# A change to a kernel

A Trainium2 kernel in Tile for eight cores. Each change is traced through the code before it is run; then its result is given, and at the end why.

## The inputs

From the reference program:

~~~python
kernel_name = 'mk_flamingo_gated_d2_seqx_r8_683344'
~~~

The reference program's inputs, by name, type and shape, before any split over the cores:

~~~text
x: bfloat16 [8, 128, 256]
ctx_1024: bfloat16 [8, 128, 128]
fside_BxSx2_0: bfloat16 [8, 128, 2]
g_xattn: bfloat16 [2]
g_ffn: bfloat16 [2]
L0_xattn_Wq: bfloat16 [256, 2048]
L0_xattn_Wk: bfloat16 [128, 2048]
L0_xattn_Wv: bfloat16 [128, 2048]
L0_xattn_Wo: bfloat16 [2048, 256]
L0_xattn_gq: bfloat16 [128]
L0_xattn_gk: bfloat16 [128]
L0_ffn_W_up: bfloat16 [1024, 256]
L0_ffn_W_gate: bfloat16 [1024, 256]
L0_ffn_W_down: bfloat16 [256, 1024]
L1_xattn_Wq: bfloat16 [256, 256]
L1_xattn_Wkv: bfloat16 [128, 512]
L1_xattn_Wout: bfloat16 [256, 256]
L1_xattn_bout: bfloat16 [256]
L1_ffn_gate_w: bfloat16 [8, 256]
L1_ffn_w_gate: bfloat16 [8, 256, 176]
L1_ffn_w_up: bfloat16 [8, 256, 176]
L1_ffn_w_down: bfloat16 [8, 176, 256]
~~~

## The kernel

This version passes the check below.

~~~python
import math
from contextlib import ExitStack
import numpy as np
from concourse import mybir
F32 = mybir.dt.float32
BF = mybir.dt.bfloat16
H16 = mybir.dt.float16
A = mybir.AluOpType
ACT = mybir.ActivationFunctionType
AX = mybir.AxisListType
_ALL = ("core_a", "core_b", "hbm")
GROUPS = [list(range(8))]
def input_shard_spec():
    return {
        "x": (_ALL, None, None),
        "ctx_1024": (_ALL, None, None),
        "fside_BxSx2_0": (_ALL, None, None),
        "L0_ffn_W_up": (_ALL, None),
        "L0_ffn_W_gate": (_ALL, None),
        "L0_ffn_W_down": (None, _ALL),
    }
def _tables():
    p = np.arange(128)
    ident = np.eye(128, dtype=np.float32)
    one = np.ones((128, 16), np.float32)
    mask = np.zeros((128, 32), np.float32)
    for h in range(32):
        i, j = h // 12, h % 12
        mask[8 * j : 8 * j + 8, h] = 1.0
        mask[96 + j if i < 2 else (64 + j if j < 4 else 92 + j), h] = 1.0
    esel = np.zeros((128, 1408), np.float32)
    for e in range(8):
        esel[e, e * 176 : (e + 1) * 176] = 1.0
    t16 = np.concatenate([ident, one, mask], 1).astype(np.float16)
    return t16, esel.astype(np.float16)
HOP = {"PE": 0.06, "ACT": 0.15, "DVE": 0.13, "POOL": 0.1, "NET": 0.0}
CROSS = 0.19
SLACK = 0.0
EPS = 0.3
class Plan:
    POOLS = {"b": 6, "c": 1}
    def __init__(self):
        self.ops = []
    def __call__(self, eng, dur, f, *deps, ready=0.0, new=None, use=()):
        users = set(use) | ({new} if new else set())
        self.ops.append([eng, dur, f, [d for d in deps if d is not None], ready, new, users])
        return len(self.ops) - 1
    def lag(self, a, b):
        return HOP[self.ops[b][0]] if self.ops[a][0] == self.ops[b][0] else CROSS
    def run(self):
        ops, n = self.ops, len(self.ops)
        after = [[] for _ in ops]
        for i, o in enumerate(ops):
            for d in o[3]:
                after[d].append(i)
        rank = [0.0] * n
        for i in range(n - 1, -1, -1):
            rank[i] = ops[i][1] + (SLACK if ops[i][0] == "NET" else 0.0) + max([self.lag(i, j) + rank[j] for j in after[i]], default=0.0)
        users = {}
        for i, o in enumerate(ops):
            for k in o[6]:
                users.setdefault(k, []).append(i)
        end, free, left = {}, {}, set(range(n))
        taken = {k: [] for k in self.POOLS}
        def start(i):
            eng, _, _, deps, ready, new, _ = ops[i]
            if any(d not in end for d in deps):
                return None
            t = max([ready, free.get(eng, 0.0)] + [end[d] + self.lag(d, i) for d in deps])
            if new:
                pool = "c" if new[:2] == "c:" else "b"
                if len(taken[pool]) >= self.POOLS[pool]:
                    old = users[taken[pool][-self.POOLS[pool]]]
                    if any(u not in end for u in old):
                        return None
                    t = max([t] + [end[u] + CROSS for u in old])
            return t
        while left:
            cand = {}
            for i in left:
                t = start(i)
                if t is not None:
                    cand.setdefault(ops[i][0], []).append((-rank[i], i, t))
            best = None
            for c in cand.values():
                pick, limit = None, 1e9
                for _, i, t in sorted(c):
                    if t + ops[i][1] <= limit + EPS:
                        if pick is None or t < pick[0] - 1e-9:
                            pick = (t, i)
                        limit = min(limit, t)
                if best is None or pick[0] < best[0]:
                    best = pick
            t, i = best
            left.discard(i)
            end[i] = t + ops[i][1]
            if ops[i][0] != "NET":
                free[ops[i][0]] = end[i]
            if ops[i][5]:
                taken["c" if ops[i][5][:2] == "c:" else "b"].append(ops[i][5])
            if ops[i][2] is not None:
                ops[i][2]()
def kernel(tc, ins, outs):
    nc = tc.nc
    out = outs[0]
    t16_np, te_np = _tables()
    d16 = nc.inline_tensor(t16_np, name="tab_half")
    de = nc.inline_tensor(te_np, name="tab_experts")
    V, S, G, PE = nc.vector, nc.scalar, nc.gpsimd, nc.tensor
    with (
        tc.sbuf_pool(name="sb", bufs=1) as sb,
        tc.sbuf_pool(name="wk", bufs=4) as wk,
        tc.psum_pool(name="pb", bufs=6) as pb,
        tc.psum_pool(name="pt", bufs=1) as pt,
        tc.psum_pool(name="py", bufs=1) as py,
        tc.manual_schedule(),
        ExitStack() as stack,
    ):
        def P(shape=(128, 512), dt=F32):
            return pb.tile(list(shape), dt, name="bank", tag="bank")
        shelf = pt.tile([128, 512], F32, name="shelf")
        cols = shelf[:, 0:64]
        def SM(w, dt=F32):
            v = shelf[:, 64:192]
            return v[:, :w] if dt == F32 else v.bitcast(dt)[:, :w]
        def J(ap):
            return ap.rearrange("p (j t) -> p j t", t=128)
        def sbt(shape, dt, name):
            return sb.tile(shape, dt, name=name)
        xb = sbt([128, 256], BF, "xb")
        ctx = sbt([128, 128], BF, "ctx")
        t16 = sbt([128, 176], H16, "t16")
        esel = sbt([128, 1408], H16, "esel")
        pos = sbt([128, 2], BF, "pos")
        gqk = sbt([128, 2], F32, "gqk")
        gates = sbt([128, 4], F32, "gates")
        wsh = sbt([128, 3, 256], BF, "wsh")
        wq = [sbt([128, 2, 512], BF, f"wq{c}") for c in range(4)]
        wk_ = [sbt([128, 512], BF, f"wk{c}") for c in range(4)]
        wv = [sbt([128, 512], BF, f"wv{c}") for c in range(4)]
        wo = [sbt([128, 4, 256], BF, f"wo{c}") for c in range(4)]
        def load_k(eng, c):
            eng.dma_start(out=wk_[c][:], in_=ins["L0_xattn_Wk"][:, c * 512 : (c + 1) * 512])
        def load_q(eng, c):
            eng.dma_start(out=wq[c][:], in_=ins["L0_xattn_Wq"][:, c * 512 : (c + 1) * 512].rearrange("(a p) n -> p a n", p=128))
        def load_v(eng, c):
            eng.dma_start(out=wv[c][:], in_=ins["L0_xattn_Wv"][:, c * 512 : (c + 1) * 512])
        nc.sync.dma_start(out=xb[:], in_=ins["x"][0])
        nc.scalar.dma_start(out=pos[:], in_=ins["fside_BxSx2_0"][0])
        G.dma_start(out=ctx[:], in_=ins["ctx_1024"][0])
        nc.sync.dma_start(out=t16[:], in_=d16[:, :])
        load_q(nc.scalar, 0)
        load_k(nc.sync, 0)
        G.dma_start(out=gates[:, 0:2], in_=ins["g_xattn"].rearrange("(o n) -> o n", o=1).to_broadcast([128, 2]))
        G.dma_start(out=gates[:, 2:4], in_=ins["g_ffn"].rearrange("(o n) -> o n", o=1).to_broadcast([128, 2]))
        nc.sync.dma_start(out=wsh[:, 0, :], in_=ins["L0_ffn_W_up"][:, :])
        nc.sync.dma_start(out=wsh[:, 1, :], in_=ins["L0_ffn_W_gate"][:, :])
        nc.sync.dma_start(
            out=wsh[:, 2, :].rearrange("p (a e) -> p a e", a=2),
            in_=ins["L0_ffn_W_down"].rearrange("(a p) e -> p a e", p=128),
        )
        load_v(nc.sync, 0)
        w1kv = sbt([128, 512], BF, "w1kv")
        nc.sync.dma_start(out=w1kv[:], in_=ins["L1_xattn_Wkv"][:, :])
        for c in range(1, 4):
            load_k(nc.sync, c)
            load_q(nc.sync, c)
            load_v(nc.sync, c)
        for c in range(4):
            nc.sync.dma_start(out=wo[c][:], in_=ins["L0_xattn_Wo"][c * 512 : (c + 1) * 512, :].rearrange("(a p) n -> p a n", p=128))
        w1q = sbt([128, 2, 256], BF, "w1q")
        w1o = sbt([128, 2, 256], BF, "w1o")
        bo = sbt([128, 256], BF, "bo")
        gw = sbt([128, 256], BF, "gw")
        mg = sbt([128, 2, 1408], BF, "mg")
        mu = sbt([128, 2, 1408], BF, "mu")
        md = sbt([128, 11, 256], BF, "md")
        nc.sync.dma_start(out=w1q[:], in_=ins["L1_xattn_Wq"].rearrange("(a p) n -> p a n", p=128))
        nc.sync.dma_start(out=w1o[:], in_=ins["L1_xattn_Wout"].rearrange("(a p) n -> p a n", p=128))
        nc.sync.dma_start(out=bo[:], in_=ins["L1_xattn_bout"].rearrange("(o n) -> o n", o=1).to_broadcast([128, 256]))
        V.memset(gw[:], 0.0)
        nc.sync.dma_start(out=gw[0:8, :], in_=ins["L1_ffn_gate_w"][:, :])
        nc.sync.dma_start(out=esel[:], in_=de[:, :])
        def load_experts():
            for a in range(2):
                for t, k in ((mg, "L1_ffn_w_gate"), (mu, "L1_ffn_w_up")):
                    nc.sync.dma_start(
                        out=t[:, a, :].rearrange("p (e f) -> p e f", e=8),
                        in_=ins[k][:, a * 128 : (a + 1) * 128, :].rearrange("e p f -> p e f"),
                    )
            nc.sync.dma_start(out=md[:], in_=ins["L1_ffn_w_down"].rearrange("e f d -> (e f) d").rearrange("(a p) d -> p a d", p=128))
        KR = (4.0, 6.6, 8.2, 9.8)
        QR = (4.3, 7.4, 9.0, 10.6)
        VR = (5.8, 7.8, 9.4, 11.0)
        OR = (11.8, 12.6, 13.4, 14.2)
        ident = t16[:, 0:128]
        ones = t16[:, 128:129]
        mask = t16[:, 144:176]
        def spread(col):
            return col.to_broadcast([128, 128])
        cst = sbt([128, 2], F32, "cst")
        onesf = sbt([128, 128], F32, "onesf")
        v1 = sbt([128, 32, 9], H16, "v1")
        wte = sbt([128, 128], H16, "wte")
        warm = sbt([128, 512], H16, "warm")
        freq = sbt([128, 2, 2, 2, 2], F32, "freq")
        phase = sbt([128, 16], F32, "phase")
        V.memset(warm[:], 0.0)
        V.memset(cst[:, 0:1], 1e-5)
        V.memset(cst[:, 1:2], -0.5)
        V.memset(phase[:, 0:8], 0.25)
        V.memset(phase[:, 8:16], 0.0)
        for i, f in enumerate((1.0, 0.01)):
            f = f / (2 * math.pi)
            V.memset(freq[:, 0, :, i, :], f)
            for w in range(2):
                V.memset(freq[:, 1, :, i, w : w + 1], f if w else -f)
        V.memset(onesf[:], 1.0)
        V.memset(v1[:], 1.0)
        V.memset(wte[:], 0.0)
        eps, mhalf = cst[:, 0:1], cst[:, 1:2]
        table = S.preload_act_table_set
        part = sbt([128, 3], F32, "part")
        allp = sbt([128, 8, 3], F32, "allp")
        tern = sbt([128, 768], BF, "tern")
        allw = sbt([128, 8, 768], BF, "allw")
        fin = sbt([128, 256], BF, "fin")
        every = sbt([128, 8, 256], BF, "every")
        cc = stack.enter_context(tc.collective(replica_groups=GROUPS, shared_outs=[allp[:], allw[:], every[:]], sems=6))
        def send(k, dst, src):
            inc = cc.remote_dma_broadcast_einops(dst, src, remote_sem=cc.sems[k], repeat="R p f -> S p R f")
            cc.wait_inc(cc.sems[k], inc, acquire=[dst])
        def heat(n):
            w = P()
            for _ in range(n):
                PE.matmul(w[:], lhsT=warm[:, 0:128], rhs=warm[:], start=True, stop=True)
        op = Plan()
        def hot(n, dep, name):
            op("PE", 0.263 * n, lambda: heat(n), dep, new=name)
        D = {}
        def layernorm(tag, xin, dep, pow_=False):
            st, ag, ve = sbt([128, 6], F32, f"st{tag}"), sbt([128, 2], F32, f"ag{tag}"), sbt([128, 2], F32, f"ve{tag}")
            xh, xT = sbt([128, 256], H16, f"xh{tag}"), sbt([128, 2, 128], H16, f"xT{tag}")
            r = ve[:, 1:2]
            h = op("DVE", 0.335, lambda: V.bn_stats(out=st[:], in_=xin), dep, ready=2.3)
            h = op("DVE", 0.075, lambda: V.bn_aggr(out=ag[:], in_=st[:]), h)
            if pow_:
                h = op("DVE", 0.07, lambda: V.tensor_scalar(out=ve[:, 0:1], in0=ag[:, 1:2], scalar1=1e-5, scalar2=None, op0=A.add), h)
                h = op("POOL", 0.5, lambda: G.tensor_tensor(out=r, in0=ve[:, 0:1], in1=mhalf, op=A.pow), h)
            else:
                h = op("ACT", 0.15, lambda: S.activation(ve[:, 0:1], ag[:, 1:2], ACT.Ln, bias=eps), h)
                h = op("ACT", 0.1, lambda: S.activation(r, ve[:, 0:1], ACT.Exp, scale=-0.5), h)
            rs = h
            h = op("DVE", 0.3, lambda: V.tensor_scalar(out=xh[:], in0=xin, scalar1=ag[:, 0:1], scalar2=r, op0=A.subtract, op1=A.mult), h)
            return to_cols(xh, xT, h), xT, rs, (ag[:, 0:1], r)
        def to_cols(src, dst, dep):
            d = {}
            key = f"c:T{dep}"
            def tr():
                d["t"] = SM(256, H16)
                for a in range(2):
                    PE.transpose(d["t"][:, a * 128 : (a + 1) * 128], src[:, a * 128 : (a + 1) * 128], ident)
            h = op("PE", 0.13, tr, dep, new=key)
            return op("DVE", 0.2, lambda: V.tensor_copy(dst[:], J(d["t"])), h, use=[key])
        table("silu_and_others")
        heat(6)
        ctxT = sbt([128, 128], BF, "ctxT")
        g = sbt([128, 1], F32, "g")
        turn = sbt([128, 16], F32, "turn")
        near = sbt([128, 16], F32, "near")
        csn = sbt([128, 16], H16, "csn")
        csr = sbt([128, 2, 16, 8], H16, "csr")
        CS = sbt([128, 2, 128], H16, "CS")
        tg = sbt([128, 4], F32, "tg")
        hf = sbt([128, 1], F32, "hf")
        def ctx_T():
            D["ctx"] = SM(128)
            PE.matmul(D["ctx"], lhsT=ctx[:], rhs=ident, start=True, stop=True)
        h_ctx = op("PE", 0.06, ctx_T, ready=3.5, new="c:ctx")
        h_ctx = op("DVE", 0.2, lambda: V.tensor_copy(ctxT[:], D["ctx"]), h_ctx, use=["c:ctx"])
        MAGIC = 12582912.0
        def angle(p):
            v = lambda t: t[:].rearrange("p (a c d) -> p a c d", a=2, c=2)[:, :, p, :]
            f = freq[:].rearrange("p a c i w -> p a c (i w)")[:, :, p, :]
            V.scalar_tensor_tensor(out=v(turn), in0=f, scalar=posf[:, p : p + 1], in1=v(phase), op0=A.mult, op1=A.add)
        posf = sbt([128, 2], F32, "posf")
        h = op("DVE", 0.07, lambda: V.tensor_copy(posf[:], pos[:]), ready=2.5)
        h = op("DVE", 0.2, lambda: (angle(0), angle(1)), h)
        h = op("DVE", 0.08, lambda: V.tensor_scalar(out=near[:], in0=turn[:], scalar1=MAGIC, scalar2=MAGIC, op0=A.add, op1=A.subtract), h)
        h = op("DVE", 0.07, lambda: V.tensor_tensor(out=turn[:], in0=turn[:], in1=near[:], op=A.subtract), h)
        h_sin = op("ACT", 0.11, lambda: S.activation(csn[:], turn[:], ACT.Sin, scale=6.283185), h, ready=3.0)
        h_t1 = op("ACT", 1.28, lambda: table("natural_log_exp_and_others"), h_sin)
        h = op("POOL", 0.15, lambda: G.tensor_scalar(out=tg[:], in0=gates[:], scalar1=30.0, scalar2=None, op0=A.min), ready=5.5)
        h = op("ACT", 0.1, lambda: S.activation(tg[:], tg[:], ACT.Exp, scale=2.0), h, h_t1)
        h = op("DVE", 0.07, lambda: V.tensor_scalar(out=tg[:], in0=tg[:], scalar1=1.0, scalar2=None, op0=A.add), h)
        h = op("DVE", 0.09, lambda: V.reciprocal(tg[:], tg[:]), h)
        h_tg = op("DVE", 0.07, lambda: V.tensor_scalar(out=tg[:], in0=tg[:], scalar1=-2.0, scalar2=1.0, op0=A.mult, op1=A.add), h)
        h_csr = op("POOL", 0.34, lambda: G.tensor_copy(csr[:], csn[:].rearrange("p (i d) -> p i d", i=2).unsqueeze(2).to_broadcast([128, 2, 16, 8])), h_sin)
        op("POOL", 0.18, lambda: G.tensor_scalar(out=hf[:], in0=tg[:, 3:4], scalar1=0.5, scalar2=None, op0=A.mult), h_tg)
        h_x, xT0, h_r, _ = layernorm(0, xb[:], None, pow_=True)
        def load_g():
            G.dma_start(out=gqk[:, 0:1], in_=ins["L0_xattn_gq"].rearrange("(p o) -> p o", o=1))
            G.dma_start(out=gqk[:, 1:2], in_=ins["L0_xattn_gk"].rearrange("(p o) -> p o", o=1))
        h = op("POOL", 1.1, load_g, h_r)
        h = op("NET", 2.0, None, h)
        h_g = op("POOL", 0.15, lambda: G.tensor_tensor(out=g[:], in0=gqk[:, 0:1], in1=gqk[:, 1:2], op=A.mult), h)
        INV = 1.0 / math.sqrt(128.0)
        D["y0"] = py.tile([128, 256], F32, name="y")
        def l0_chunk(c, prev):
            d = {}
            b = lambda k: f"{k}{c}"
            def w16(k):
                d[k] = wk.tile([128, 4, 128], H16, name=k)
                return d[k]
            def mm4(k, f):
                def run():
                    d[k] = P()
                    for j in range(4):
                        f(d[k][:, j * 128 : (j + 1) * 128], j)
                return run
            def rms(k):
                o = c * 12 + (0 if k == "k" else 4)
                def ssq():
                    for j in range(4):
                        PE.matmul(cols[:, o + j : o + j + 1], lhsT=d["s" + k][:, j, :], rhs=ones, start=True, stop=True)
                def ln():
                    d["l" + k] = wk.tile([128, 4], F32, name="l" + k)
                    S.activation(d["l" + k][:], cols[:, o : o + 4], ACT.Ln, scale=1.0 / 128.0, bias=eps)
                def ex():
                    d["c" + k] = wk.tile([128, 4], H16, name="c" + k)
                    S.activation(d["c" + k][:], d["l" + k][:], ACT.Exp, scale=-0.5)
                return ssq, ln, ex
            def side(k, mm, dur, dep, ready, sq_eng):
                h = op("PE", dur, mm, dep, ready=ready, new=b(k + "p"))
                h = op("ACT", 0.478, lambda: S.activation(w16(k + "r")[:], J(d[k + "p"][:]), ACT.Copy), h, h_t1, use=[b(k + "p")])
                eng, t = (V, 0.335) if sq_eng == "DVE" else (G, 1.1)
                h_raw = h
                h = op(sq_eng, t, lambda: eng.tensor_tensor(out=w16("s" + k)[:], in0=d[k + "r"][:], in1=d[k + "r"][:], op=A.mult), h)
                ssq, ln, ex = rms(k)
                h = op("PE", 0.12, ssq, h, new="c:" + b("ss" + k))
                h = op("ACT", 0.15, ln, h, use=["c:" + b("ss" + k)])
                h = op("ACT", 0.1, ex, h)
                h = op("PE", 0.264, mm4("R" + k, lambda o, j: PE.matmul(o, lhsT=spread(d["c" + k][:, j : j + 1]), rhs=ident, start=True, stop=True)), h, new=b("R" + k))
                if k == "k":
                    return op("DVE", 0.663, lambda: V.scalar_tensor_tensor(out=w16("kh")[:], in0=d["kr"][:], scalar=g[:], in1=J(d["Rk"][:]), op0=A.mult, op1=A.mult), h, h_raw, h_g, use=[b("Rk")])
                return op("DVE", 0.602, lambda: V.tensor_tensor(out=w16("qh")[:], in0=d["qr"][:], in1=J(d["Rq"][:]), op=A.mult), h, h_raw, use=[b("Rq")])
            def kmm(o, j):
                PE.matmul(o, lhsT=wk_[c][:, j * 128 : (j + 1) * 128], rhs=ctxT[:], start=True, stop=True)
            def qmm(o, j):
                for a in range(2):
                    PE.matmul(o, lhsT=wq[c][:, a, j * 128 : (j + 1) * 128], rhs=xT0[:, a, :], start=(a == 0), stop=(a == 1))
            h_k = side("k", mm4("kp", kmm), 0.264, h_ctx, KR[c], "POOL")
            h_q = side("q", mm4("qp", qmm), 0.53, h_x, QR[c], "DVE" if c == 0 else "POOL")
            def scoresT(o, j):
                PE.matmul(o, lhsT=d["kh"][:, j, :], rhs=d["qh"][:, j, :], start=(j == 0), stop=False, skip_group_check=True)
            def rowmax():
                d["m"] = wk.tile([128, 4], H16, name="mx")
                V.tensor_reduce(out=d["m"][:], in_=J(d["sc"][:]), axis=AX.X, op=A.max, negate=True)
            def submax():
                for j in range(4):
                    PE.matmul(d["st"][:, j * 128 : (j + 1) * 128], lhsT=spread(d["m"][:, j : j + 1]), rhs=ident, start=False, stop=(j == 3), skip_group_check=True)
            h_s = op("PE", 0.264, mm4("sc", lambda o, j: PE.matmul(o, lhsT=d["qh"][:, j, :], rhs=d["kh"][:, j, :], start=True, stop=True)), h_k, h_q, new=b("sc"))
            h_m = op("DVE", 0.6, rowmax, h_s, use=[b("sc")])
            h_t = op("PE", 0.264, mm4("st", scoresT), h_s, new=b("st"))
            h = op("PE", 0.264, submax, h_m, h_t, use=[b("st")])
            h_e = op("ACT", 0.478, lambda: S.activation(w16("pT")[:], J(d["st"][:]), ACT.Exp, scale=INV), h, use=[b("st")])
            def vmm():
                d["vp"] = P()
                PE.matmul(d["vp"][:], lhsT=ctxT[:], rhs=wv[c][:], start=True, stop=True)
            h = op("PE", 0.264, vmm, h_ctx, ready=VR[c], new=b("vp"))
            h_v = op("ACT", 0.478, lambda: S.activation(w16("vt")[:], J(d["vp"][:]), ACT.Copy), h, use=[b("vp")])
            o = c * 12 + 8
            def sums():
                for j in range(4):
                    PE.matmul(cols[:, o + j : o + j + 1], lhsT=d["pT"][:, j, :], rhs=ones, start=True, stop=True)
            def recip():
                d["ri"] = wk.tile([128, 4], H16, name="ri")
                with nc.allow_low_precision("fp16 row scale"):
                    V.reciprocal(d["ri"][:], cols[:, o : o + 4])
            h = op("PE", 0.12, sums, h_e, new="c:" + b("sm"))
            h = op("DVE", 0.09, recip, h, use=["c:" + b("sm")])
            h_a = op("PE", 0.264, mm4("op", lambda o_, j: PE.matmul(o_, lhsT=d["vt"][:, j, :], rhs=d["pT"][:, j, :], start=True, stop=True)), h_e, h_v, new=b("op"))
            h_o = op("ACT", 0.478, lambda: S.activation(w16("or")[:], J(d["op"][:]), ACT.Copy), h_a, use=[b("op")])
            h = op("PE", 0.264, mm4("rs", lambda o_, j: PE.matmul(o_, lhsT=spread(d["ri"][:, j : j + 1]), rhs=ident, start=True, stop=True)), h, h_a, new=b("rs"))
            h = op("DVE", 0.602, lambda: V.tensor_tensor(out=w16("on")[:], in0=d["or"][:], in1=J(d["rs"][:]), op=A.mult), h, h_o, use=[b("rs")])
            def wout():
                for j in range(4):
                    PE.matmul(D["y0"][:], lhsT=d["on"][:, j, :], rhs=wo[c][:, j, :], start=(c == 0 and j == 0), stop=(c == 3 and j == 3))
            return op("PE", 0.53, wout, h, prev, ready=OR[c]), h_e, h_o
        h_y, l0_act = None, []
        for c in range(4):
            h_y, h_e, h_o = l0_chunk(c, h_y)
            l0_act += [h_e, h_o]
        tot = sbt([128, 3], F32, "tot")
        scl = sbt([128, 3], F32, "scl")
        thr = sbt([128, 6], F32, "thr")
        gt = sbt([128, 3, 256], BF, "gt")
        lt = sbt([128, 3, 256], BF, "lt")
        neg = sbt([128, 3, 256], BF, "neg")
        nsu = sbt([128, 1], F32, "nsu")
        fs = sbt([128, 1], F32, "fs")
        h = op("DVE", 0.87, lambda: V.tensor_reduce(out=part[:], in_=wsh[:], axis=AX.X, op=A.add, apply_absolute_value=True), ready=5.8)
        h = op("POOL", 0.1, lambda: send(0, allp[:], part[:]), h)
        h = op("NET", 2.6, None, h)
        h = op("DVE", 0.1, lambda: V.tensor_reduce(out=tot[:], in_=allp[:].rearrange("p r f -> p f r"), axis=AX.X, op=A.add), h)
        h = op("PE", 0.45, lambda: PE.matmul(cols[:, 48:51], lhsT=onesf[:], rhs=tot[:], start=True, stop=True), h, new="c:tot")
        h = op("DVE", 0.07, lambda: V.tensor_scalar(out=scl[:], in0=cols[:, 48:51], scalar1=1.0 / (1024 * 256), scalar2=1e-8, op0=A.mult, op1=A.add), h, use=["c:tot"])
        h_scl = h
        h1 = op("DVE", 0.07, lambda: V.tensor_scalar(out=thr[:, 0:3], in0=scl[:], scalar1=0.5, scalar2=None, op0=A.mult), h)
        h2 = op("DVE", 0.07, lambda: V.tensor_scalar(out=thr[:, 3:6], in0=scl[:], scalar1=-0.5, scalar2=None, op0=A.mult), h)
        h_nsu = op("POOL", 0.18, lambda: G.tensor_scalar(out=nsu[:], in0=scl[:, 0:1], scalar1=-1.0, scalar2=None, op0=A.mult), h_scl)
        h = op("POOL", 0.15, lambda: G.tensor_tensor(out=fs[:], in0=scl[:, 1:2], in1=scl[:, 2:3], op=A.mult), h_scl)
        h_fs = op("POOL", 0.15, lambda: G.tensor_tensor(out=fs[:], in0=fs[:], in1=tg[:, 2:3], op=A.mult), h, h_tg)
        hs = []
        for i in range(3):
            a_ = op("DVE", 0.196, lambda i=i: V.tensor_scalar(out=gt[:, i, :], in0=wsh[:, i, :], scalar1=thr[:, i : i + 1], scalar2=None, op0=A.is_gt), h1)
            b_ = op("DVE", 0.196, lambda i=i: V.tensor_scalar(out=lt[:, i, :], in0=wsh[:, i, :], scalar1=thr[:, 3 + i : 4 + i], scalar2=None, op0=A.is_lt), h2)
            hs += [a_, b_]
        hn = [
            op("POOL", 0.62, lambda i=i: G.tensor_tensor(out=neg[:, i, :], in0=lt[:, i, :], in1=gt[:, i, :], op=A.subtract), hs[2 * i], hs[2 * i + 1])
            for i in range(3)
        ]
        def tern_T():
            D["tp"] = P((128, 768), BF)
            for i in range(6):
                PE.transpose(D["tp"][:, i * 128 : (i + 1) * 128], neg[:, i // 2, (i % 2) * 128 : (i % 2 + 1) * 128], identb[:])
        identb = sbt([128, 128], BF, "identb")
        h_idb = op("POOL", 0.3, lambda: G.tensor_copy(identb[:], ident), ready=3.2)
        h = op("PE", 0.4, tern_T, *hn, h_idb, new="tp")
        h = op("DVE", 0.465, lambda: V.tensor_copy(tern[:], D["tp"][:]), h, use=["tp"])
        def hold():
            for t in (mg, mu):
                G.memset(t[0:1, :, 0:1], 0.0)
        h = op("POOL", 0.1, lambda: send(1, allw[:], tern[:]), h)
        op("SP", 1.0, load_experts, op("POOL", 0.06, hold, h))
        h_w = op("NET", 5.6, None, h)
        w1qs = sbt([128, 2, 256], BF, "w1qs")
        w1ks = sbt([128, 256], BF, "w1ks")
        k1 = sbt([128, 3, 128], H16, "k1")
        q1 = sbt([128, 3, 128], H16, "q1")
        kbd = sbt([128, 32, 128], H16, "kbd")
        peak = [sbt([128, 128], H16, f"peak{i}") for i in range(4)]
        V.memset(k1[:], 1.0)
        V.memset(q1[:], 0.0)
        for t in peak:
            V.memset(t[:], 0.0)
        ROWS = (96, 96, 64)
        gwT = sbt([128, 2, 128], BF, "gwT")
        gsum = sbt([128, 8], F32, "gsum")
        def rot():
            D["cs"] = P((128, 256))
            for i in range(2):
                PE.matmul(D["cs"][:, i * 128 : (i + 1) * 128], lhsT=csr[:, i].rearrange("p n d -> p (n d)"), rhs=ident, start=True, stop=True)
        LATE = 6.0
        h = op("PE", 0.11, rot, h_csr, ready=LATE, new="cs")
        h_CS = op("DVE", 0.33, lambda: V.tensor_copy(CS[:], J(D["cs"][:])), h, use=["cs"])
        def swap(dst, src, i):
            G.tensor_copy(dst.rearrange("p (n w) -> p n w", w=2)[:, :, i : i + 1], src.rearrange("p (n w) -> p n w", w=2)[:, :, 1 - i : 2 - i])
        hk, hq = [], []
        for i in range(2):
            hk.append(op("POOL", 0.24, lambda i=i: swap(w1ks[:], w1kv[:, 0:256], i), ready=6.5))
            hq.append(op("POOL", 0.38, lambda i=i: swap(w1qs[:].rearrange("p a n -> p (a n)"), w1q[:].rearrange("p a n -> p (a n)"), i), ready=15.5))
        def rope(name, i):
            n, o = ROWS[i], (i % 2) * 256
            D["rt", name, i] = tmp = wk.tile([128, 2, 128], H16, name="rt")
            V.tensor_tensor(out=tmp[:n], in0=D[name, i // 2][:n, o : o + 256].rearrange("p (s t) -> p s t", s=2), in1=CS[:n], op=A.mult)
        def rope2(name, i, dst):
            n, tmp = ROWS[i], D["rt", name, i]
            V.tensor_tensor(out=dst[:n, i, :], in0=tmp[:n, 0, :], in1=tmp[:n, 1, :], op=A.add)
        def k1_mm(i):
            if i != 1:
                D["k1p", i // 2] = P((128, 512 if i == 0 else 256))
            for s_, w in ((0, w1kv), (1, w1ks)):
                o = (i % 2) * 256 + s_ * 128
                PE.matmul(D["k1p", i // 2][: ROWS[i], o : o + 128], lhsT=w[:, i * 96 : i * 96 + ROWS[i]], rhs=ctxT[:], start=True, stop=True)
        h_bd = []
        h = None
        for i in range(3):
            h = op("PE", 0.132, lambda i=i: k1_mm(i), h_ctx, h, h_CS, *hk, new=None if i == 1 else f"k1p{i // 2}", use=[f"k1p{i // 2}"])
            h1 = op("DVE", 0.33, lambda i=i: rope("k1p", i), h, h_CS, use=[f"k1p{i // 2}"])
            h1 = op("DVE", 0.13, lambda i=i: rope2("k1p", i, k1), h1)
            for gi in range(3 * i, min(3 * i + 3, 8)):
                h_bd.append(op(
                    "POOL", 1.0,
                    lambda i=i, gi=gi: G.tensor_tensor(
                        out=kbd[:, gi * 4 : gi * 4 + 4, :],
                        in0=k1[:, i, :].unsqueeze(1).to_broadcast([128, 4, 128]),
                        in1=mask[:, gi * 4 : gi * 4 + 4].unsqueeze(2).to_broadcast([128, 4, 128]),
                        op=A.mult,
                    ), h1,
                ))
        def v1_mm():
            D["v1p"] = P((128, 256))
            PE.matmul(D["v1p"][:], lhsT=ctxT[:], rhs=w1kv[:, 256:512], start=True, stop=True)
        h = op("PE", 0.11, v1_mm, h_ctx, ready=8.0, new="v1p")
        h_v1 = op("ACT", 0.27, lambda: S.activation(v1[:, :, 0:8], D["v1p"][:].rearrange("p (h d) -> p h d", h=32), ACT.Copy), h, use=["v1p"])
        l0_act.append(h_v1)
        x1 = sbt([128, 256], F32, "x1")
        h_x1 = op("DVE", 0.4, lambda: V.scalar_tensor_tensor(out=x1[:], in0=D["y0"][:], scalar=tg[:, 0:1], in1=xb[:], op0=A.mult, op1=A.add), h_y)
        hot(8, h_y, "heat1")
        h_x, xT1, h_r, _ = layernorm(1, x1[:], h_x1)
        h_t2 = op("ACT", 1.28, lambda: table("silu_and_others"), h_r, *l0_act)
        def gw_T():
            D["gwp"] = P((128, 256))
            for a in range(2):
                PE.matmul(D["gwp"][:, a * 128 : (a + 1) * 128], lhsT=gw[:, a * 128 : (a + 1) * 128], rhs=ident, start=True, stop=True)
        def gw_sum():
            D["gws"] = P((128, 8))
            for a in range(2):
                PE.matmul(D["gws"][:], lhsT=ones[:].to_broadcast([128, 128]), rhs=gwT[:, a, 0:8], start=(a == 0), stop=(a == 1))
        h = op("PE", 0.13, gw_T, h_x, new="gwp")
        h_gw = op("DVE", 0.33, lambda: V.tensor_copy(gwT[:], J(D["gwp"][:])), h, use=["gwp"])
        h = op("PE", 0.06, gw_sum, h_gw, new="gws")
        h_gs = op("DVE", 0.07, lambda: V.tensor_scalar(out=gsum[:], in0=D["gws"][:], scalar1=-1.0, scalar2=None, op0=A.mult), h, use=["gws"])
        def y1_new():
            D["y1"] = py.tile([128, 256], F32, name="y")
        ffn = {}
        def up_mm(i, c):
            def run():
                ffn[i, c] = P()
                for j in range(4):
                    for a in range(2):
                        PE.matmul(ffn[i, c][:, j * 128 : (j + 1) * 128], lhsT=allw[:, c * 4 + j, i * 256 + a * 128 : i * 256 + (a + 1) * 128], rhs=xT1[:, a, :], start=(a == 0), stop=(a == 1))
            return op("PE", 0.53, run, h_x, h_w, new=f"ffn{i}{c}")
        su = [sbt([128, 4, 128], H16, f"su{c}") for c in range(2)]
        hd = [sbt([128, 4, 128], H16, f"hd{c}") for c in range(2)]
        hu_ = [up_mm(0, 0), up_mm(0, 1)]
        hg_ = [up_mm(1, 0), up_mm(1, 1)]
        h_y = None
        hsu = []
        for c in range(2):
            h1 = op("ACT", 0.571, lambda c=c: S.activation(su[c][:], J(ffn[0, c][:]), ACT.Silu, scale=nsu[:]), hu_[c], h_t2, h_nsu, use=[f"ffn0{c}"])
            hsu.append(h1)
            h2 = op("DVE", 0.602, lambda c=c: V.tensor_tensor(out=hd[c][:], in0=su[c][:], in1=J(ffn[1, c][:]), op=A.mult), h1, hg_[c], use=[f"ffn1{c}"])
            def down(c=c):
                if c == 0:
                    y1_new()
                for j in range(4):
                    PE.matmul(D["y1"][:], lhsT=hd[c][:, j, :], rhs=allw[:, c * 4 + j, 512:768], start=(c == 0 and j == 0), stop=(c == 1 and j == 3))
            h_y = op("PE", 0.53, down, h2, h_y, h_x1)
        x2 = sbt([128, 256], F32, "x2")
        h_x2 = op("DVE", 0.4, lambda: V.scalar_tensor_tensor(out=x2[:], in0=D["y1"][:], scalar=fs[:], in1=x1[:], op0=A.mult, op1=A.add), h_y, h_fs)
        h_t3 = op("ACT", 1.28, lambda: table("natural_log_exp_and_others"), *hsu)
        hot(8, h_y, "heat2")
        h_x, xT2, h_r, _ = layernorm(2, x2[:], h_x2)
        hot(1, h_x - 1, "heat3")
        op.ops[h_r - 1][3].append(h_t3)
        def q1_mm(i):
            if i != 1:
                D["q1p", i // 2] = P((128, 512 if i == 0 else 256))
            for s_, w in ((0, w1q), (1, w1qs)):
                o = (i % 2) * 256 + s_ * 128
                for b in range(2):
                    PE.matmul(D["q1p", i // 2][: ROWS[i], o : o + 128], lhsT=w[:, b, i * 96 : i * 96 + ROWS[i]], rhs=xT2[:, b, :], start=(b == 0), stop=(b == 1))
        h, h_q1 = h_x, []
        for i in range(3):
            h = op("PE", 0.264, lambda i=i: q1_mm(i), h, h_CS, *hq, new=None if i == 1 else f"q1p{i // 2}", use=[f"q1p{i // 2}"])
            h1 = op("DVE", 0.33, lambda i=i: rope("q1p", i), h, h_CS, use=[f"q1p{i // 2}"])
            h_q1.append(op("DVE", 0.13, lambda i=i: rope2("q1p", i, q1), h1))
        INV8 = 1.0 / math.sqrt(8.0)
        o1 = sbt([128, 256], H16, "o1")
        hot(3, h, "heat4")
        def slot(gi):
            return (gi // 3, gi // 3, 96 + 4 * (gi % 3)) if gi < 6 else (2, gi - 4, (64, 96)[gi - 6])
        def l1_scores(gi):
            i, m, o = slot(gi)
            def scores():
                if gi == 0:
                    D["o1", 0] = py.tile([128, 144], F32, name="y")[:]
                    D["o1", 1] = shelf[:, 64:208]
                D["sc", gi] = P()
                n = ROWS[i]
                PE.matmul(D["sc", gi][:], lhsT=q1[:n, i, :], rhs=kbd[:n, gi * 4 : gi * 4 + 4, :].rearrange("p j t -> p (j t)"), start=True, stop=True)
            def rowmax():
                V.tensor_reduce(out=peak[m][:, o : o + 4], in_=J(D["sc", gi][:]), axis=AX.X, op=A.max, negate=True)
            h = op("PE", 0.264, scores, h_q1[i], h_bd[gi], h_x2, new=f"Lsc{gi}")
            return op("DVE", 0.6, rowmax, h, use=[f"Lsc{gi}"])
        def l1_rows(m, rows, deps, readers):
            i, key = min(m, 2), f"c:pk{deps[0]}"
            def tr():
                D["pk", m] = SM(128, H16)
                PE.transpose(D["pk", m], peak[m][:], ident)
            h = op("PE", 0.066, tr, *deps, new=key)
            return op("ACT", 0.16, lambda: S.activation(q1[rows, i, :], D["pk", m][rows, :], ACT.Copy), h, *readers, use=[key])
        def l1_group(gi, dep):
            i, m, o = slot(gi)
            n = (108, 108, 68, 100)[m] if gi else 100
            def scoresT():
                D["st", gi] = P()
                for j in range(4):
                    PE.matmul(D["st", gi][:, j * 128 : (j + 1) * 128], lhsT=kbd[:n, gi * 4 + j, :], rhs=q1[:n, i, :], start=True, stop=True)
            def expo():
                D["pT", gi] = wk.tile([128, 4, 128], H16, name="p1T")
                S.activation(D["pT", gi][:], J(D["st", gi][:]), ACT.Exp, scale=INV8)
            def av():
                for j in range(4):
                    h = gi * 4 + j
                    PE.matmul(D["o1", gi // 4][:, h % 16 * 9 : (h % 16 + 1) * 9], lhsT=D["pT", gi][:, j, :], rhs=v1[:, h, :], start=True, stop=True)
            h = op("PE", 0.264, scoresT, dep, new=f"Lst{gi}")
            last_st[0] = h
            h_e = op("ACT", 0.478, expo, h, use=[f"Lst{gi}"])
            key = {"new": "c:o1"} if gi == 4 else {"use": ["c:o1"]} if gi > 4 else {}
            return op("PE", 0.12, av, h_e, h_v1, hav[-1] if hav else None, **key), h_e
        last_st = [None]
        h_m = [l1_scores(gi) for gi in range(8)]
        hav, hex_ = [], []
        for m, rows, gs in ((0, slice(96, 108), (0,)), (0, slice(96, 108), (1, 2)), (1, slice(96, 108), (3, 4, 5)), (2, slice(64, 68), (6,)), (3, slice(96, 100), (7,))):
            h = l1_rows(m, rows, [h_m[gi] for gi in gs], last_st if gs[0] == 1 else [])
            for gi in gs:
                a_, e_ = l1_group(gi, h)
                hav.append(a_)
                hex_.append(e_)
        r1 = sbt([128, 32, 1], F32, "r1")
        o1T = sbt([128, 2, 128], H16, "o1T")
        h_y = None
        def o1_T(a):
            D[("oT", a)] = P((128, 128), H16)
            PE.transpose(D[("oT", a)][:], o1[:, a * 128 : (a + 1) * 128], ident)
        def w1_out(a):
            if a == 0:
                D["y2"] = P((128, 256))
                PE.matmul(D["y2"][:], lhsT=ident, rhs=bo[:], start=True, stop=False)
            PE.matmul(D["y2"][:], lhsT=o1T[:, a, :], rhs=w1o[:, a, :], start=False, stop=(a == 1))
        for a in range(2):
            hh = slice(a * 16, (a + 1) * 16)
            v = lambda a=a: D["o1", a].rearrange("p (h e) -> p h e", e=9)
            held = ["c:o1"] if a else []
            h = op("DVE", 0.165, lambda hh=hh, v=v: V.reciprocal(r1[:, hh, :], v()[:, :, 8:9]), *hav[a * 4 : a * 4 + 4], use=held)
            h = op("DVE", 0.2, lambda hh=hh, a=a, v=v: V.tensor_tensor(out=o1[:, a * 128 : (a + 1) * 128].rearrange("p (h d) -> p h d", h=16), in0=v()[:, :, 0:8], in1=r1[:, hh, :].to_broadcast([128, 16, 8]), op=A.mult), h, use=held)
            h = op("PE", 0.06, lambda a=a: o1_T(a), h, new=f"oT{a}")
            h = op("DVE", 0.13, lambda a=a: V.tensor_copy(o1T[:, a, :], D[("oT", a)][:]), h, use=[f"oT{a}"])
            h_y = op("PE", 0.2, lambda a=a: w1_out(a), h, h_y, last_st[0], new="y2" if a == 0 else None, use=["y2"])
        x3 = sbt([128, 256], F32, "x3")
        h_x3 = op("DVE", 0.4, lambda: V.scalar_tensor_tensor(out=x3[:], in0=D["y2"][:], scalar=tg[:, 1:2], in1=x2[:], op0=A.mult, op1=A.add), h_y, use=["y2"])
        h_x, xT3, h_r, (m3, r3) = layernorm(3, x3[:], h_x3)
        x3h = sbt([128, 2, 256], H16, "x3h")
        x3T = sbt([128, 4, 128], H16, "x3T")
        lg = sbt([128, 8], F32, "lg")
        top = sbt([128, 8], F32, "top")
        mid = sbt([128, 1], F32, "mid")
        keep = sbt([128, 8], F32, "keep")
        th = sbt([128, 8], F32, "th")
        wT = sbt([128, 128], H16, "wT")
        def x3_T():
            D["x3T"] = P((128, 512), H16)
            for k in range(4):
                PE.transpose(D["x3T"][:, k * 128 : (k + 1) * 128], x3h[:, k // 2, (k % 2) * 128 : (k % 2 + 1) * 128], ident)
        def logits():
            D["lg"] = P((128, 8))
            for k in range(4):
                PE.matmul(D["lg"][:], lhsT=x3T[:, k, :], rhs=gwT[:, k % 2, 0:8], start=(k == 0), stop=(k == 3))
        hot(5, h_y, "heat5")
        h = op("ACT", 0.3, lambda: S.activation(x3h[:, 0, :], x3[:], ACT.Copy), h_x3)
        h = op("DVE", 0.335, lambda: V.tensor_tensor(out=x3h[:, 1, :], in0=x3[:], in1=x3h[:, 0, :], op=A.subtract), h, h_r - 2)
        h = op("PE", 0.27, x3_T, h, new="x3T")
        h = op("DVE", 0.33, lambda: V.tensor_copy(x3T[:], J(D["x3T"][:])), h, use=["x3T"])
        h = op("PE", 0.12, logits, h, h_gw, new="lg")
        h_t4 = op("ACT", 1.28, lambda: table("silu_and_others"), h_r, *hex_)
        h_lg = op("DVE", 0.08, lambda: V.scalar_tensor_tensor(out=lg[:], in0=gsum[:], scalar=m3, in1=D["lg"][:], op0=A.mult, op1=A.add), h, h_gs, use=["lg"])
        h = op("DVE", 0.07, lambda: V.max(top[:], lg[:]), h_lg)
        h_mid = op("DVE", 0.13, lambda: V.tensor_scalar(out=mid[:], in0=top[:, 0:1], scalar1=top[:, 1:2], scalar2=-0.5, op0=A.add, op1=A.mult), h)
        h_mid = op("DVE", 0.1, lambda: V.tensor_tensor(out=mid[:], in0=mid[:], in1=r3, op=A.mult), h_mid, h_r)
        h_keep = op("DVE", 0.13, lambda: V.tensor_scalar(out=keep[:], in0=lg[:], scalar1=top[:, 1:2], scalar2=None, op0=A.is_ge), h)
        h = op("ACT", 0.25, lambda: S.activation(th[:], lg[:], ACT.Tanh, bias=mid[:], scale=r3), h_mid, h_t4)
        h = op("DVE", 0.08, lambda: V.scalar_tensor_tensor(out=wte[:, 0:8], in0=th[:], scalar=1.0, in1=keep[:], op0=A.add, op1=A.mult), h, h_keep)
        def w_T():
            D["wT"] = SM(128, H16)
            PE.transpose(D["wT"], wte[:], ident)
        h = op("PE", 0.06, w_T, h, h_x, new="c:wT")
        h_wT = op("DVE", 0.13, lambda: V.tensor_copy(wT[:], D["wT"]), h, use=["c:wT"])
        NT = (4, 4, 3)
        gu = {}
        def gu_mm(i, c):
            def run():
                gu[i, c] = P()
                for j in range(NT[c]):
                    for a in range(2):
                        f0 = (c * 4 + j) * 128
                        PE.matmul(gu[i, c][:, j * 128 : (j + 1) * 128], lhsT=(mg, mu)[i][:, a, f0 : f0 + 128], rhs=xT3[:, a, :], start=(a == 0), stop=(a == 1))
            return run
        sg = [sbt([128, 512], H16, f"sg{c}") for c in range(3)]
        ws = [sbt([128, 512], H16, f"ws{c}") for c in range(3)]
        sw = [sbt([128, 512], H16, f"sw{c}") for c in range(3)]
        hw = [sbt([128, 512], H16, f"hw{c}") for c in range(3)]
        hgs, hus = [], []
        for c in range(3):
            hgs.append(op("PE", 0.132 * NT[c], gu_mm(0, c), h_x, new=f"gu0{c}"))
            hus.append(op("PE", 0.132 * NT[c], gu_mm(1, c), h_x, hgs[-1], new=f"gu1{c}"))
        h_y = None
        def route(c):
            def run():
                D["wp", c] = P()
                for j in range(NT[c]):
                    f0 = (c * 4 + j) * 128
                    PE.matmul(D["wp", c][:, j * 128 : (j + 1) * 128], lhsT=esel[:, f0 : f0 + 128], rhs=wT[:], start=True, stop=True)
            return run
        def down(c):
            def run():
                if c == 0:
                    D["y3"] = py.tile([128, 256], F32, name="y")
                for j in range(NT[c]):
                    PE.matmul(D["y3"][:], lhsT=hw[c][:, j * 128 : (j + 1) * 128], rhs=md[:, c * 4 + j, :], start=(c == 0 and j == 0), stop=(c == 2 and j == NT[c] - 1))
            return run
        for c in range(3):
            n = NT[c] * 128
            h_sg = op("ACT", 0.1 + n * 0.00074, lambda c=c, n=n: S.activation(sg[c][:, :n], gu[0, c][:, :n], ACT.Silu), hgs[c], h_t4, use=[f"gu0{c}"])
            h = op("PE", 0.066 * NT[c], route(c), h_wT, new=f"wp{c}")
            h = op("ACT", 0.1 + n * 0.00074, lambda c=c, n=n: S.activation(ws[c][:, :n], D["wp", c][:, :n], ACT.Copy), h, use=[f"wp{c}"])
            h1 = op("DVE", 0.07 + n * 0.00104, lambda c=c, n=n: V.tensor_tensor(out=sw[c][:, :n], in0=sg[c][:, :n], in1=gu[1, c][:, :n], op=A.mult), h_sg, hus[c], use=[f"gu1{c}"])
            h = op("DVE", 0.07 + n * 0.00052, lambda c=c, n=n: V.tensor_tensor(out=hw[c][:, :n], in0=sw[c][:, :n], in1=ws[c][:, :n], op=A.mult), h, h1)
            h_y = op("PE", 0.132 * NT[c], down(c), h, h_y)
        h = op("DVE", 0.4, lambda: V.scalar_tensor_tensor(out=fin[:], in0=D["y3"][:], scalar=hf[:], in1=x3[:], op0=A.mult, op1=A.add), h_y)
        op.run()
        for i in range(4):
            pp = slice(i * 32, (i + 1) * 32)
            send(2 + i, every[pp, :, :], fin[pp, :])
        for i in range(4):
            pp = slice(i * 32, (i + 1) * 32)
            (nc.sync, nc.scalar)[i % 2].dma_start(out=out[:, pp, :].rearrange("b p f -> p b f"), in_=every[pp, :, :])
~~~

## The check

Each version is built for the chip and then run in the instruction-level simulator with its race detector on. The run must end, and the outputs must be finite and agree with the reference within bounds. A version can fail by a data race, a semaphore race, a deadlock, NaN or inf, wrong values, a read of memory that it has not written, or a refusal by the build. The simulator fills memory that was never written with NaN and refuses most reads of bytes that still belong to an earlier tile. Tile gives a tile its slot at its first write; tiles of one tag take their slots in the order in which the code first writes them, while other ready work may be reordered; a deadlock over slots is found when the kernel is built.

## Change 1, to the kernel above

~~~diff
--- before.py
+++ after.py
@@ -36,7 +36,29 @@
 HOP = {"PE": 0.06, "ACT": 0.15, "DVE": 0.13, "POOL": 0.1, "NET": 0.0}
 CROSS = 0.19
 SLACK = 0.0
-EPS = 0.3
+EPS = 0.2
+ORDER = (
+    8.4, 2.01, 0.58, 0, -2.4, -4.86, -17.08, 0.45, 7.87, -6.7, -11.15, 0, 7.01, 11.29, 5.19, 7.99, 16.63, 8.13, -4.66,
+    5.22, 33.37, 2.15, 22.43, -0.42, -2.88, 16.1, 1.3, 5.56, -2.61, 1.63, -4.68, -0.34, 16.63, 7.76, 7.06, -5.5,
+    -0.74, 0.54, 4.46, 5.1, -2.74, 1.13, -0.43, 15.22, -13.57, 26.58, 1.96, -0.58, -1.85, -12.28, -4.62, 1.31, -1.13,
+    -0.72, -7.35, -7.99, -3.66, 0.95, -0.72, 0, -8.88, 44.91, -6.83, 0, -0.72, 0, 22.5, 2.4, 1.88, 0, -4.72, 1.06,
+    -7.07, -2.37, -0.77, 20.59, 1.56, 0, -1.38, -0.24, -2.13, -3.56, -1.37, -1.67, -15.42, 0.91, 0.55, 10.55, -72.04,
+    -0.55, -2.18, -1.3, 5.88, 80.68, 0.7, 16.6, 0, -1.14, -3.13, -13.69, 0.52, 26.7, -7.88, -17.25, 10.14, -29.48,
+    -38.76, 0, -0.84, -9.57, 0, 0, 12.22, 6.39, 6.41, -9.06, 7.84, 1.89, -11.51, -3.84, 17.31, 0, 6.33, 8.41, 6.09, 0,
+    1.25, -3.33, -1.6, -9.01, 1.78, 4.5, 0, 0, 0.14, -4.01, -1.24, -0.62, 12.73, -0.8, -0.65, 0, -4.62, 0, 0.93, 3.36,
+    -4.57, 2.25, -22.59, -9.24, -4.91, -7.31, -6.93, -7.64, -0.97, -5.97, 7.63, -10.16, -2.6, -18, -0.86, 0, 0, 3.97,
+    -13.29, -3.37, -1.91, -17.33, -22.19, -8.88, -4.27, -3.29, -9.09, -5.21, -5.35, -3.65, -9.99, -9.29, 0.97, -14.84,
+    -5.78, -16.73, -12.08, -26.62, -14.23, 2.26, -10.84, -17, -19.47, -24.67, -17.9, -2.06, -5.19, -19.44, 12.01,
+    0.05, -1.52, 4.24, 16.49, 11.26, 6.3, 6.06, 4.14, 3.45, 3.93, 26.88, -4.05, -6.34, 3.43, 13.97, 0.09, 60.56,
+    14.69, 7, 3.41, 13.64, 9.61, 10.29, 8.41, -3.63, 4.96, -2.24, 3.96, 3.04, 7.23, 0, 9.2, -5.31, 2.67, -3.19, -7.32,
+    0.2, 0, 0, 18.62, -5.66, 0, -38.75, -1.75, 11.83, -5.76, -11.52, 0.1, 2.07, -5.73, -13.16, -37.26, -15.43, -4.64,
+    -1.1, 10.67, 1.33, -2.62, 1.99, -25.71, -60.95, -8.93, -20.77, -5.94, -2.17, -7.06, -8.92, 0.6, -6.3, 5.66, -8.98,
+    -4.63, 5.75, 15.23, -2.63, -3.95, -5.76, 2.77, 3.62, -13.79, -4.38, -2.24, 0.59, 4.36, -4.82, 0.25, -2.61, -3.44,
+    4.01, 8.99, 0.78, 2.22, 0.98, -1.9, -11.54, -6.57, 0.58, -8.05, -0.74, -2.66, -30.9, 5.85, -8.87, 3.38, -2.77,
+    -17.09, 8.09, 23.62, 3.57, 0.19, 3.29, 6.74, -2.62, -0.8, 3.27, 6.56, 16.66, -4.83, -0.08, 15.31, 1.26, 1.42,
+    -3.81, 6.95, -0.13, -5.54, -0.29, 17.42, 2.28, 2.79, 2.79, 23.32, 2.28, 2.22, 7.62, -14.65, 5.59, 2.73, 18.83,
+    11.86, 3.31, 4.36, 0, 14.44, -8.25, 5.01, 30.07, -12.81, 8.44, -16.2, -2.38, -46.79, -0.81, -3.07, 3.26, 0,
+)
 class Plan:
     POOLS = {"b": 6, "c": 1}
     def __init__(self):
@@ -56,6 +78,7 @@
         rank = [0.0] * n
         for i in range(n - 1, -1, -1):
             rank[i] = ops[i][1] + (SLACK if ops[i][0] == "NET" else 0.0) + max([self.lag(i, j) + rank[j] for j in after[i]], default=0.0)
+        rank = [a + b for a, b in zip(rank, ORDER)]
         users = {}
         for i, o in enumerate(ops):
             for k in o[6]:
@@ -590,7 +613,7 @@
                 for j in range(4):
                     PE.matmul(D["st", gi][:, j * 128 : (j + 1) * 128], lhsT=kbd[:n, gi * 4 + j, :], rhs=q1[:n, i, :], start=True, stop=True)
             def expo():
-                D["pT", gi] = wk.tile([128, 4, 128], H16, name="p1T")
+                D["pT", gi] = sbt([128, 4, 128], H16, f"p1T{gi}")
                 S.activation(D["pT", gi][:], J(D["st", gi][:]), ACT.Exp, scale=INV8)
             def av():
                 for j in range(4):
~~~

### Trace

1. The diff, hunk by hunk.
   - `EPS` goes from 0.3 to 0.2; it is read only in `Plan.run`.
   - `ORDER` is new, a tuple of floats.
   - `rank = [a + b for a, b in zip(rank, ORDER)]` biases the priority of each planned op.
   - `expo` takes `sbt([128, 4, 128], H16, f"p1T{gi}")` from pool `sb` (bufs=1, eight names) in place of tag `p1T` in `wk` (bufs=4).

   No semaphore, PSUM shape or index changes directly; the emission order does.

2. Is `ORDER` long enough? `zip` cuts `rank` to the shorter list, and `-rank[i]` would then fail.
   - Ops before the chunks: 0 to 24 (ctx 2, angle chain 5, `h_t1`, tg 5, csr, hf, layernorm 7, gains 3).
   - A chunk: two `side` of 8, scores to exp 5, v 2, sums 2, `op` 2, `rs` 2, wout 1, so 30; four chunks give 25 to 144.
   - Ternary part 145 to 171. CS and swaps 172 to 177. k1 and kbd 178 to 194. v1 195 and 196. `x1` is 197.
   - `heat1` to `x2` ends at 221. `t3` to `heat4` ends at 241. Scores 242 to 257. Rows and groups 258 to 291. Output 292 to 301. `x3` is 302.
   - Layernorm 3 to `wT` ends at 325. `gu` 326 to 331. Three times six 332 to 349. `fin` is 350. Total 351.
   - Entries by printed row: 19, 17, 17, 19, 17, 17, 20, 20, 18, 16, 15, 17, 19, 18, 17, 17, 17, 17, 17, 17. The sum is 351, an exact match.

3. Does a biased rank let an op run before its input? `start` returns None when `any(d not in end for d in deps)`, so declared dependencies hold for any rank. The exposure is limited to reads with no declared dependency, and to the bank pools.

4. Undeclared reads.
   - `h_x1` reads `tg[:, 0:1]` but depends only on `h_y`. The tg ops are 8 to 12, biased 7.87, -6.7, -11.15, 0, 7.01. If op 12 were emitted after op 197, `x1` would use a half-made gate.
   - Op 8 is ready at 5.5 and op 9 also needs `h_t1`. `pick` replaces a high-rank candidate when a lower-rank one can finish by `limit + EPS` and starts earlier; 0.07 + 0.09 + 0.07 us of DVE work fits any idle gap.
   - `x1` waits for four chunks, the last with `ready=OR[c]` = 14.2, and then for the wout matmuls of 0.53 plus two hops of 0.19. DVE has gaps in the ramp and again in that last wait. The full tg chain therefore falls before op 197, though no dependency states it.

5. Other undeclared reads.
   - `fin` reads `hf` (op 14, bias 5.19). It needs only a 0.18 POOL gap in the whole later kernel.
   - `gu_mm` reads `mg` and `mu`, loaded by op 170 behind `hold`, op 169 (bias -5.21). Both become startable just after `send(1, ...)`, while `gu` needs `xT3`, two layers later and after the 5.6 us NET op. POOL has finished its squares and `kbd` work by then, since the L1 scores need `h_bd`. The loads are emitted first.

   Neither reverses.

6. Bank pool `b` (6). Can a new bank wait on an owner that itself waits for a bank? `old = users[taken[pool][-self.POOLS[pool]]]` requires all listed users of the sixth-last bank.
   - `st` is held for `submax`, which waits for `rowmax` on a bank already taken (`h_t` depends on `h_s`).
   - `rs` waits for `h_o`, whose bank `op` is already taken through `h_a`.
   - The six `gu` banks are freed by Silu and a multiply behind `h_t4`, which depends on `h_r` and `hex_`, not on `lg` or `wp`.
   - `y2` needs one later bank, `oT1`; five other allocations would have to slip between, and little remains by then.

   No cycle follows.

7. Pool `c` (1). `c:o1` starts at av of group 4 (op 278) and lasts to the output ops. The transposes for m=2 and m=3 (ops 282 and 287) need their own `c:pk` and must come first, or `best` stays None. They depend only on `h_m[6]` and `h_m[7]`, while op 278 needs the av chain of groups 0 to 3 and three rounds of rows, scores and exp on ACT. Their biases are -3.44 and .98; op 278 has 4.36 or close. Op 278 is many steps behind, so the transposes can start earlier in time and fill PE gaps. The order is not forced by a dependency, but the timing favours it strongly.

8. `p1T`. Who writes it first? `S.activation` in `expo` writes the whole tile before `av` reads it through `h_e`. Eight names with one slot each mean no tile waits on another; the old tag made the fifth tile wait for the first's `av`. The cost is 8 x 1 KiB against 4 x 1 KiB, a growth of 4 KiB per partition. A rough total is below 170 KiB; the Trainium skill (SBUF page) gives about 208 KiB usable, so space closes. ACT writes and TensorE reads fp16 SBUF, both legal.

9. Other `wk` tags under reordering. Each chunk tag (`kr`, `pT`, `ri` and so on) is taken four times for four slots. `rt` is taken six times: the fifth is a q rope, behind `x2`, and needs the `rope2` of an earlier rope, such as the first k rope. That `rope2` feeds `kbd` and is startable right after its rope, long before. No slot deadlock.

10. Accumulation order. Each op emits complete start/stop groups in one lambda, apart from `st`, `y0`, `y1`, `y2`, `y3`, which own their banks and are chained by dependency. On `shelf`, each result is one start-to-stop matmul or a transpose. The Trainium skill (PSUM page) says `first_mm` clears bits, not data, so neighbouring columns survive any order. `y` slots: `down` c=0 depends on `h_x1`, scores on `h_x2`, so each old reader is emitted first.

11. Activation tables. `h_t2` waits on `*l0_act` and `h_r`, `h_t3` on `*hsu`, the Ln of layernorm 2 got `h_t3` appended, and `h_t4` waits on `*hex_`. Exp, Ln, Silu and Tanh stay within their sets for any rank.

12. Weighing. The length of `ORDER` fits exactly, `p1T` gains room, and declared dependencies survive the bias. The riskiest accesses are `tg` in `x1` and the `c:o1` hold, ordered by planned time instead of a dependency; for `tg`, the gap-filling line `if t + ops[i][1] <= limit + EPS:` with `x1` behind the last wout closes it. The forecast is a pass.

Verdict before the run: it passes the check (chance of passing: 86 in 100).

### Result

The version passed the check.

## Why change 1 passed

A near version deadlocked:

~~~text
concourse.bass_interp.DeadlockException: Deadlock detected!
Tile p1T_1002 (needed by I-1003, InstActivation from kernel.py::617) is waiting for a slot of tag 'p1T' (without tag= or offset=, a tile's tag is its name) of pool 'wk' (bufs=4); all of that tag's slots are held by p1T_968, p1T_972, p1T_980, p1T_993.
If the tiles on a line above must be live at the same time, raise bufs= for their tag or give some of them another tag.
Core 0, ins I-1010, InstActivation from kernel.py::617 deadlocked waiting for instruction I-1003, InstActivation from kernel.py::617 to start in instruction I-1010
[cut]
~~~

From that version to this one:

~~~diff
--- before.py
+++ after.py
@@ -614,5 +614,5 @@
                     PE.matmul(D["st", gi][:, j * 128 : (j + 1) * 128], lhsT=kbd[:n, gi * 4 + j, :], rhs=q1[:n, i, :], start=True, stop=True)
             def expo():
-                D["pT", gi] = wk.tile([128, 4, 128], H16, name="p1T")
+                D["pT", gi] = sbt([128, 4, 128], H16, f"p1T{gi}")
                 S.activation(D["pT", gi][:], J(D["st", gi][:]), ACT.Exp, scale=INV8)
             def av():
~~~

The change reorders instructions by `rank = [a + b for a, b in zip(rank, ORDER)]` and `EPS = 0.2`. `start`, inside `Plan.run`, checks declared dependencies and the simulated pools `POOLS = {"b": 6, "c": 1}`. It counts no slot of the SBUF pool `wk`, so an order that it accepts can still be impossible for a `wk` tag.

The near version differs only in `D["pT", gi] = wk.tile([128, 4, 128], H16, name="p1T")`. There eight exponentials share four slots, and a slot is freed only after its `av` matmuls. The message shows a later `p1T_1002`, needed by I-1003, waiting while p1T_968, p1T_972, p1T_980 and p1T_993 hold all four slots, with another exponential, I-1010, behind it on the same engine. The release needed evidently could not happen first. Likely each `av` that would free one of the four, or PE work ahead of it, comes after the blocked activation. The rest of the cycle is cut from the message.

The line `sbt([128, 4, 128], H16, f"p1T{gi}")` gives each of the eight tiles its own name, hence its own slot in `sb`, so no exponential waits for an earlier `av` to free a slot. The rule on tags and slots comes from the message. The unchanged kernel, with the shared tag, passed under its own order.

On a chip. No chip run of this version is shown, and a pass in the simulator leaves that open.

The trace in hindsight. Step 8 decided it, with "no tile waits on another", but it treated the edit mainly as space and did not see that the shared tag deadlocks under `ORDER`.

Step 3 is false: "The exposure is limited to reads with no declared dependency, and to the bank pools." Slots of `wk` are exposed too, as the near run shows.

Step 5 is false in "bias -5.21": op 169 has -8.88, and -5.21 belongs to op 173.

Step 11 is false in "for any rank": the `tg` Exp, op 9, is neither in `l0_act` nor an ancestor of `h_t2`, so only planned time keeps it before that table load.

Steps 4, 5 and 7, and step 9 where it says "long before" of `rt`, rested on estimated timing. The pass settles `tg` in `x1`, the expert loads, the `c:o1` hold and the `rt` slots for this order only.

To carry over. When a change reorders instructions through a hand-written planner, list every tile tag whose slots the planner does not count, and check that the new order cannot start more tiles of it than it has slots before the reader that frees one of them.
